# A change to a kernel

A Trainium2 kernel in Tile for eight cores. Each change is traced through the code before it is run; then its result is given, and at the end why.

## The inputs

From the reference program:

~~~python
kernel_name = 'mk_adj_preln_d1_adj_r2_12b02e'
~~~

The reference program's inputs, by name, type and shape, before any split over the cores:

~~~text
x: bfloat16 [8, 1024, 256]
adj: bfloat16 [8, 1024, 1024]
L0_gnn_W1: bfloat16 [512, 256]
L0_gnn_b1: bfloat16 [512]
L0_gnn_gamma: bfloat16 [512]
L0_gnn_beta: bfloat16 [512]
L0_gnn_W2: bfloat16 [256, 512]
L0_gnn_b2: bfloat16 [256]
~~~

## The kernel

This version passes the check below.

~~~python
from concourse import bass, mybir
import concourse.tile as tile
from concourse.masks import make_identity
from concourse.libnrt import get_dma_mask_from_physical, logical_to_physical_core_id, PhysicalAddress
F32 = mybir.dt.float32
BF16 = mybir.dt.bfloat16
I32 = mybir.dt.int32
ACT = mybir.ActivationFunctionType
OP = mybir.AluOpType
ENG = mybir.EngineType
MESH = ("core_a", "core_b", "hbm")
P = 128
KB = 8
D = 256
HID = 512
EPS = 1e-5
TINY = 1.1754944e-38
def input_shard_spec():
    return {"x": (MESH, None, None), "adj": (MESH, None, None)}
def kernel(tc, ins, outs):
    nc = tc.nc
    x, adj = ins["x"], ins["adj"]
    W1, b1 = ins["L0_gnn_W1"], ins["L0_gnn_b1"]
    gamma, beta = ins["L0_gnn_gamma"], ins["L0_gnn_beta"]
    W2, b2 = ins["L0_gnn_W2"], ins["L0_gnn_b2"]
    out = outs[0]
    out_v = out.rearrange("r (k p) d -> p r k d", p=P)
    pe, dve, act, pool = nc.tensor, nc.vector, nc.scalar, nc.gpsimd
    with (
        tc.sbuf_pool(name="sb", bufs=1) as sb,
        tc.sbuf_pool(name="wk", bufs=3) as wk,
        tc.psum_pool(name="ps", bufs=1) as ps,
    ):
        every = [sb.tile([P, 8, D], BF16, name=f"every{k}") for k in range(KB)]
        y = [sb.tile([P, D], BF16, name=f"y{k}") for k in range(KB)]
        x_sb = sb.tile([P, KB, D], BF16, name="x_sb")
        adj_sb = sb.tile([P, KB, 1024], BF16, name="adj_sb")
        x_v = x[0].rearrange("(k p) d -> p k d", p=P)
        adj_v = adj[0].rearrange("(k p) e -> p k e", p=P)
        b1_sb = sb.tile([4, P], BF16, name="b1_sb")
        gamma_b = sb.tile([P, HID], BF16, name="gamma_b")
        w2_sb = sb.tile([P, 2, HID], BF16, name="w2_sb")
        wrow = sb.tile([P, 1024], BF16, name="wrow")
        seed = sb.tile([P, 1024 + HID], BF16, name="seed")
        h0c = sb.tile([P, D], F32, name="h0c")
        beta_b = sb.tile([P, HID], BF16, name="beta_b")
        b2_b = sb.tile([P, D], BF16, name="b2_b")
        ident = sb.tile([P, P], BF16, name="ident")
        ones = sb.tile([P, 1], BF16, name="ones")
        epsc = sb.tile([P, 1], F32, name="epsc")
        junkw = sb.tile([P, 512], BF16, name="junkw")
        h_sb = sb.tile([P, KB, D + 8], BF16, name="h_sb")
        mv = sb.tile([P, KB, 2], F32, name="mv")
        rs = sb.tile([P, KB], F32, name="rs")
        nmr = sb.tile([P, KB], F32, name="nmr")
        H = sb.tile([P, KB, 1024], BF16, name="H")
        HT = sb.tile([P, KB, 1024], BF16, name="HT")
        deg = sb.tile([P, KB], F32, name="deg")
        Be = sb.tile([P, KB], F32, name="Be")
        m1 = sb.tile([P, KB, D], BF16, name="m1")
        Ds = sb.tile([P, KB], F32, name="Ds")
        Dr = sb.tile([P, KB], F32, name="Dr")
        Dn = sb.tile([P, KB], F32, name="Dn")
        Dnh = sb.tile([P, KB], BF16, name="Dnh")
        Dnb = sb.tile([P, 1024], F32, name="Dnb")
        dprod = sb.tile([P, KB, 1024], BF16, name="dprod")
        wmean = sb.tile([P, 2], F32, name="wmean")
        vec = sb.tile([P, 4], F32, name="vec")
        w1t = sb.tile([P, 2, HID], BF16, name="w1t")
        fold = sb.tile([P, 512], F32, name="fold")
        w2g = sb.tile([P, 2, HID], BF16, name="w2g")
        w2n = sb.tile([P, 2, HID], BF16, name="w2n")
        wsum = sb.tile([P, 2], F32, name="wsum")
        w2c = sb.tile([P, 4, D + 16], BF16, name="w2c")
        vcol = sb.tile([P, 2], F32, name="vcol")
        v_dram = tc.dram_tile([D], F32, name="v_dram")
        v_b = sb.tile([P, D], F32, name="v_b")
        base = sb.tile([P, KB, D], F32, name="base")
        xb = sb.tile([P, KB, D], F32, name="xb")
        tT = sb.tile([P, 2, 1024], BF16, name="tT")
        rT = sb.tile([P, 4, 1024], BF16, name="rT")
        r2T = sb.tile([P, 4, 1024], BF16, name="r2T")
        xw2 = sb.tile([P, KB, D], BF16, name="xw2")
        mom = sb.tile([P, KB, 2], F32, name="mom")
        var = sb.tile([P, KB], F32, name="var")
        rstd = sb.tile([P, KB], F32, name="rstd")
        m2 = sb.tile([P, KB, D], BF16, name="m2")
        Hb = lambda k, e: H[:, k, e * P : (e + 1) * P]
        b1c = lambda hb: vec[:, hb : hb + 1]
        def acc(shape, name, dt=F32):
            return ps.tile(shape, dt, name=name, tag="acc", bufs=7)
        def side(shape, name, dt=F32):
            return ps.tile(shape, dt, name=name, tag="side", bufs=1)
        def load(eng, t, src):
            eng.dma_start(out=t, in_=src)
        def bn(k):
            st = wk.tile([P, 6], F32, name="bst")
            dve.bn_stats(st[:], x_sb[:, k, :])
            return st
        def aggr(k, st):
            dve.bn_aggr(mv[:, k, :], st[:])
        def ln_root(lo, hi):
            act.activation(rs[:, lo:hi], mv[:, lo:hi, 1], ACT.Abs_reciprocal_sqrt, bias=epsc[:])
            pool.tensor_scalar(nmr[:, lo:hi], mv[:, lo:hi, 0], -1.0, None, OP.mult)
        def ln_coef(lo, hi):
            pool.tensor_tensor(nmr[:, lo:hi], nmr[:, lo:hi], rs[:, lo:hi], OP.mult)
        def norm_act(k):
            act.activation(h_sb[:, k, 0:D], x_sb[:, k, :], ACT.Relu, bias=nmr[:, k : k + 1], scale=rs[:, k : k + 1])
        def compare(k):
            dve.tensor_scalar(H[:, k, :], adj_sb[:, k, :], 0.0, None, OP.not_equal)
        def spread(t, lo, hi):
            dve.stream_shuffle(t[:].bitcast(I32), seed[:, lo:hi].bitcast(I32), [0] * 32)
        def transpose_load(g):
            c, e = g // 2 * 512, g % 2 * 4
            nc.sync.dma_start_transpose(out=HT[:, e : e + 4, c : c + 512], in_=adj[0, c : c + 512, e * P : (e + 4) * P])
        def transpose_compare(g, i=None):
            c = g // 2 * 512
            for e in [g % 2 * 4 + 2 * j for j in range(2) if i is None or i == j]:
                dve.tensor_scalar(HT[:, e : e + 2, c : c + 512], HT[:, e : e + 2, c : c + 512], 0.0, None, OP.not_equal)
        sps = {}
        def s_row(k):
            for e in range(KB):
                if k == 0:
                    sps[e] = (side if e == KB - 1 else acc)([P, D + 1], "sp")
                pe.matmul(sps[e][:], lhsT=Hb(k, e), rhs=h_sb[:, k, 0 : D + 1], start=k == 0, stop=k == KB - 1)
        def s_out(es):
            for e in es:
                dve.tensor_scalar(deg[:, e : e + 1], sps[e][:, D : D + 1], 1.0, None, OP.max)
            for e in es:
                dve.reciprocal(Be[:, e : e + 1], deg[:, e : e + 1])
            for e in es:
                act.activation(m1[:, e, :], sps[e][:, 0:D], ACT.Copy, scale=Be[:, e : e + 1])
        def d_row(k):
            dve.scalar_tensor_tensor(dprod[:, k, :], H[:, k, :], 1.0, wrow[:], OP.mult, OP.mult, accum_out=Ds[:, k : k + 1])
        def d_prod(eng, k):
            eng.tensor_tensor(dprod[:, k, :], H[:, k, :], wrow[:], OP.mult)
        def d_fold(k):
            pool.tensor_tensor(fold[:], dprod[:, k, 0:512], dprod[:, k, 512:1024], OP.add)
            pool.tensor_tensor(fold[:, 0:D], fold[:, 0:D], fold[:, D : 2 * D], OP.add)
        def d_sum(k):
            act.activation(dprod[:, k, :], dprod[:, k, :], ACT.Copy, accum_out=Ds[:, k : k + 1])
        def dn(ch):
            ks = slice(ch * 4, ch * 4 + 4)
            dve.tensor_scalar(Dr[:, ks], Ds[:, ks], TINY, None, OP.max)
            dve.reciprocal(Dr[:, ks], Dr[:, ks])
            dve.scalar_tensor_tensor(Dn[:, ks], Ds[:, ks], 0.0, Dr[:, ks], OP.is_gt, OP.mult)
            dve.tensor_copy(Dnh[:, ks], Dn[:, ks])
        tps = {}
        def t_mm(ch, db, lo, hi):
            if lo == 0:
                tps[ch, db] = acc([P, 512], "tps")
            for e in range(lo, hi):
                pe.matmul(tps[ch, db][:], lhsT=m1[:, e, db * P : (db + 1) * P], rhs=HT[:, e, ch * 512 : (ch + 1) * 512], start=e == 0, stop=e == KB - 1)
        def t_out(ch, db):
            cs = slice(ch * 512, (ch + 1) * 512)
            dve.tensor_tensor(tT[:, db, cs], tps[ch, db][:], Dnb[:, cs], OP.mult)
        def dn_row(ch):
            dps = side([P, 512], "dps")
            for j in range(4):
                k = ch * 4 + j
                pe.matmul(dps[:, j * P : (j + 1) * P], lhsT=Dnh[:, k : k + 1].to_broadcast([P, P]), rhs=ident[:], start=j == 0, stop=j == 3)
            act.copy(Dnb[:, ch * 512 : (ch + 1) * 512], dps[:])
        def r_group(ch, hb):
            cs = slice(ch * 512, (ch + 1) * 512)
            rps = acc([P, 512], "rps")
            for db in range(2):
                pe.matmul(rps[:], lhsT=w1t[:, db, hb * P : (hb + 1) * P], rhs=tT[:, db, cs], start=db == 0, stop=db == 1)
            act.activation(rT[:, hb, cs], rps[:], ACT.Relu, bias=b1c(hb))
            dve.tensor_tensor(r2T[:, hb, cs], rT[:, hb, cs], rT[:, hb, cs], OP.mult)
        xps = {}
        def xw2_mm(k):
            xps[k] = (side if k == 7 else acc)([P, D + 2], "xps")
            for hb in range(4):
                pe.matmul(xps[k][:, 0 : D + 1], lhsT=rT[:, hb, k * P : (k + 1) * P], rhs=w2c[:, hb, 0 : D + 1], start=hb == 0, stop=False)
        def r2_sum(ch):
            cs = slice(ch * 512, (ch + 1) * 512)
            dve.tensor_tensor(r2T[:, 0:2, cs], r2T[:, 0:2, cs], r2T[:, 2:4, cs], OP.add)
            dve.tensor_tensor(r2T[:, 0, cs], r2T[:, 0, cs], r2T[:, 1, cs], OP.add)
        def xw2_ssq(k):
            pe.matmul(xps[k][:, D + 1 : D + 2], lhsT=r2T[:, 0, k * P : (k + 1) * P], rhs=ones[:], start=False, stop=True)
            dve.tensor_copy(mom[:, k, :], xps[k][:, D : D + 2])
        def norms(ch):
            ks = slice(ch * 4, ch * 4 + 4)
            dve.tensor_tensor(var[:, ks], mom[:, ks, 0], mom[:, ks, 0], OP.mult)
            dve.tensor_tensor(var[:, ks], mom[:, ks, 1], var[:, ks], OP.subtract)
            dve.tensor_scalar(var[:, ks], var[:, ks], 0.0, None, OP.max)
            act.activation(rstd[:, ks], var[:, ks], ACT.Abs_reciprocal_sqrt, bias=epsc[:])
        def xw2_out(k):
            if k % 2 == 0:
                act.activation(xw2[:, k, :], xps[k][:, 0:D], ACT.Copy, scale=rstd[:, k : k + 1])
            else:
                dve.tensor_scalar(xw2[:, k, :], xps[k][:, 0:D], rstd[:, k : k + 1], None, OP.mult)
        mps = {}
        def m_mm(e, lo, hi):
            if lo == 0:
                mps[e] = acc([P, D], "mps")
            for k in range(lo, hi):
                pe.matmul(mps[e][:], lhsT=Hb(k, e), rhs=xw2[:, k, :], start=k == 0, stop=k == KB - 1)
        def m_out(e):
            dve.scalar_tensor_tensor(m2[:, e, :], mps[e][:], Be[:, e : e + 1], v_b[:], OP.mult, OP.add)
        with tc.manual_schedule(engines={ENG.SP, ENG.PE, ENG.DVE, ENG.Activation, ENG.Pool}):
            row = lambda v: v.rearrange("(o d) -> o d", o=1)
            pool.memset(seed[:], 0.0)
            load(nc.sync, x_sb[:, 0:2, :], x_v[:, 0:2, :])
            xl = lambda k: load(nc.sync, x_sb[:, k : k + 2, :], x_v[:, k : k + 2, :])
            al = lambda k: load(nc.sync, adj_sb[:, k, :], adj_v[:, k, :])
            al(0)
            xl(2)
            al(1)
            xl(4)
            al(2)
            al(3)
            al(4)
            xl(6)
            load(nc.sync, seed[0:P:32, 0:1024], adj[0, 0:1, :].to_broadcast([4, 1024]))
            al(5)
            al(6)
            load(nc.sync, seed[0:P:32, 1024:], row(gamma).to_broadcast([4, HID]))
            load(nc.sync, b1_sb[:], b1.rearrange("(a p) -> a p", p=P))
            al(7)
            for g in range(3):
                transpose_load(g)
            load(nc.sync, w2_sb[:], W2.rearrange("(a p) d -> p a d", p=P))
            transpose_load(3)
            nc.sync.dma_start_transpose(out=w1t[:], in_=W1[:, :])
            load(nc.sync, beta_b[:], row(beta).to_broadcast([P, HID]))
            load(nc.sync, b2_b[:], row(b2).to_broadcast([P, D]))
            dve.memset(junkw[:], 0.0)
            dve.memset(epsc[:], EPS)
            act.activation(rstd[:, 0:1], epsc[:], ACT.Abs_reciprocal_sqrt, bias=epsc[:])
            make_identity(nc, ident[:])
            pool.memset(h_sb[:, :, D : D + 1], 1.0)
            pool.memset(ones[:], 1.0 / HID)
            pool.memset(w2c[:, :, D : D + 1], 1.0 / HID)
            def warm(n):
                wps = side([P, 512], "wps")
                for i in range(n):
                    pe.matmul(wps[:], lhsT=junkw[:, 0:P], rhs=junkw[:], start=True, stop=True)
            warm(8)
            def ln(lo, hi):
                st = [bn(k) for k in range(lo, hi)]
                for k in range(lo, hi):
                    aggr(k, st[k - lo])
                ln_root(lo, hi)
                ln_coef(lo, hi)
            aggr(0, bn(0))
            act.activation(rs[:, 0:1], mv[:, 0:1, 1], ACT.Abs_reciprocal_sqrt, bias=epsc[:])
            dve.tensor_scalar(h0c[:], x_sb[:, 0, :], mv[:, 0, 0:1], None, OP.subtract)
            compare(0)
            act.activation(h_sb[:, 0, 0:D], h0c[:], ACT.Relu, scale=rs[:, 0:1])
            s_row(0)
            ln(1, 3)
            compare(1)
            norm_act(1)
            s_row(1)
            norm_act(2)
            ln(3, 5)
            compare(2)
            s_row(2)
            norm_act(3)
            norm_act(4)
            ln(5, 6)
            compare(3)
            s_row(3)
            norm_act(5)
            compare(4)
            s_row(4)
            ln(6, 8)
            compare(5)
            spread(wrow, 0, 1024)
            s_row(5)
            norm_act(6)
            norm_act(7)
            compare(6)
            s_row(6)
            d_prod(dve, 0)
            d_sum(0)
            compare(7)
            s_row(7)
            for k in range(4, KB):
                d_prod(pool, k)
            d_fold(7)
            d_prod(dve, 1)
            s_out((0, 1))
            s_out((2, 3))
            transpose_compare(0, 0)
            transpose_compare(0, 1)
            s_out((4, 5))
            s_out((6, 7))
            d_row(2)
            d_sum(1)
            d_sum(4)
            transpose_compare(1)
            d_row(3)
            d_sum(5)
            transpose_compare(2)
            dn(0)
            spread(gamma_b, 1024, 1024 + HID)
            for a in range(2):
                dve.scalar_tensor_tensor(w2g[:, a, :], w2_sb[:, a, :], 1.0, gamma_b[:], OP.mult, OP.mult, accum_out=wsum[:, a : a + 1])
            dve.tensor_scalar(wmean[:], wsum[:], 1.0 / HID, None, OP.mult)
            transpose_compare(3)
            t_mm(0, 0, 0, 4)
            t_mm(0, 1, 0, 4)
            t_mm(0, 0, 4, 8)
            t_mm(0, 1, 4, 8)
            t_mm(1, 0, 0, 4)
            dn_row(0)
            t_mm(1, 1, 0, 4)
            vps = acc([P, 4], "vps", BF16)
            pe.transpose(vps[:], b1_sb[:], ident[0:4, 0:4])
            t_out(0, 0)
            t_out(0, 1)
            d_sum(6)
            act.activation(fold[:, 0:D], fold[:, 0:D], ACT.Copy, accum_out=Ds[:, 7:8])
            act.copy(vec[:], vps[:])
            dn(1)
            for a in range(2):
                dve.tensor_scalar(w2n[:, a, :], w2g[:, a, :], wmean[:, a : a + 1], None, OP.subtract)
                nc.sync.dma_start_transpose(out=w2c[:, :, a * P : (a + 1) * P], in_=w2n[:, a, :])
            t_mm(1, 0, 4, 8)
            t_mm(1, 1, 4, 8)
            vprod = []
            for a in range(2):
                t = sb.tile([P, HID], F32, name=f"vprod{a}")
                pool.tensor_tensor(t[:], w2_sb[:, a, :], beta_b[:], OP.mult)
                vprod.append(t)
            pool.tensor_tensor(xb[:], x_sb[:], b2_b[:].unsqueeze(1).to_broadcast([P, KB, D]), OP.add)
            pool.tensor_tensor(base[:], xb[:], h_sb[:, :, 0:D], OP.add)
            r_group(0, 0)
            r_group(0, 1)
            dn_row(1)
            t_out(1, 0)
            t_out(1, 1)
            r_group(0, 2)
            r_group(0, 3)
            r2_sum(0)
            for hb in range(4):
                r_group(1, hb)
            r2_sum(1)
            for a in range(2):
                act.activation(vprod[a][:], vprod[a][:], ACT.Copy, accum_out=vcol[:, a : a + 1])
            nc.sync.dma_start(out=v_dram[:].rearrange("(a p) -> p a", p=P), in_=vcol[:])
            nc.sync.dma_start(out=v_b[:], in_=row(v_dram).to_broadcast([P, D]))
            for ch in range(2):
                for k in range(ch * 4, ch * 4 + 4):
                    xw2_mm(k)
                for k in range(ch * 4, ch * 4 + 4):
                    xw2_ssq(k)
                norms(ch)
                for k in range(ch * 4, ch * 4 + 4):
                    xw2_out(k)
            for e in range(4):
                m_mm(e, 0, 4)
            for e in range(4):
                m_mm(e, 4, 8)
                m_out(e)
            for e in range(4, KB):
                m_mm(e, 0, KB)
                m_out(e)
            for k in range(KB):
                yps = acc([P, D], "yps")
                for e in range(KB):
                    pe.matmul(yps[:], lhsT=HT[:, e, k * P : (k + 1) * P], rhs=m2[:, e, :], start=e == 0, stop=e == KB - 1)
                dve.scalar_tensor_tensor(y[k][:], yps[:], Dn[:, k : k + 1], base[:, k, :], OP.mult, OP.add)
        with tc.collective(replica_groups=[list(range(8))], shared_outs=[t[:] for t in every], sems=KB) as cc:
            for arm in tc.SwitchCoreId([ENG.Pool, ENG.SP], n=256):
                rank = arm.logical % 8
                src = int(arm) % 128
                dst = logical_to_physical_core_id(arm.logical - rank, arm.node_id_4, trn_type="TRN2")
                if rank == 0:
                    cc.wait_entry_barrier(synchronizes=[t[:] for t in every])
                    inc = 0
                    for r in range(1, 8):
                        other = logical_to_physical_core_id(arm.logical + r, arm.node_id_4, trn_type="TRN2")
                        inc += get_dma_mask_from_physical(other, dst).bit_count()
                    for k in range(2):
                        nc.sync.dma_start(out=out_v[:, 0, k, :], in_=y[k][:])
                    for k in range(KB):
                        if k >= 2:
                            nc.sync.dma_start(out=out_v[:, 0, k, :], in_=y[k][:])
                        cc.wait_inc(cc.sems[k], inc, acquire=[every[k][:]])
                        nc.sync.dma_start(out=out_v[:, 1:8, k, :], in_=every[k][:, 1:8, :])
                else:
                    pa = PhysicalAddress.from_phys(dst, node_id=arm.node_id_4)
                    mask = get_dma_mask_from_physical(src, dst)
                    for k in range(KB):
                        cc.remote_dma(
                            every[k][:, rank, :], y[k][:], remote_sem=cc.sems[k],
                            pid=pa.pnc, routing_id=pa.rid, dma_engine_mask=mask,
                        )
~~~

## The check

Each version is built for the chip and then run in the instruction-level simulator with its race detector on. The run must end, and the outputs must be finite and agree with the reference within bounds. A version can fail by a data race, a semaphore race, a deadlock, NaN or inf, wrong values, a read of memory that it has not written, or a refusal by the build. The simulator fills memory that was never written with NaN and refuses most reads of bytes that still belong to an earlier tile. Tile gives a tile its slot at its first write; tiles of one tag take their slots in the order in which the code first writes them, while other ready work may be reordered; a deadlock over slots is found when the kernel is built.

## Change 1, to the kernel above

~~~diff
--- before.py
+++ after.py
@@ -41,8 +41,9 @@
         gamma_b = sb.tile([P, HID], BF16, name="gamma_b")
         w2_sb = sb.tile([P, 2, HID], BF16, name="w2_sb")
         wrow = sb.tile([P, 1024], BF16, name="wrow")
-        seed = sb.tile([P, 1024 + HID], BF16, name="seed")
-        h0c = sb.tile([P, D], F32, name="h0c")
+        seed = sb.tile([P, HID], BF16, name="seed")
+        sel = sb.tile([P, P], BF16, name="sel")
+        hc = sb.tile([P, 2, D], F32, name="hc")
         beta_b = sb.tile([P, HID], BF16, name="beta_b")
         b2_b = sb.tile([P, D], BF16, name="b2_b")
         ident = sb.tile([P, P], BF16, name="ident")
@@ -99,17 +100,26 @@
             return st
         def aggr(k, st):
             dve.bn_aggr(mv[:, k, :], st[:])
-        def ln_root(lo, hi):
+        def root(lo, hi):
             act.activation(rs[:, lo:hi], mv[:, lo:hi, 1], ACT.Abs_reciprocal_sqrt, bias=epsc[:])
-            pool.tensor_scalar(nmr[:, lo:hi], mv[:, lo:hi, 0], -1.0, None, OP.mult)
-        def ln_coef(lo, hi):
-            pool.tensor_tensor(nmr[:, lo:hi], nmr[:, lo:hi], rs[:, lo:hi], OP.mult)
+        def coef(lo, hi):
+            dve.scalar_tensor_tensor(nmr[:, lo:hi], mv[:, lo:hi, 0], -1.0, rs[:, lo:hi], OP.mult, OP.mult)
+        def center(k):
+            dve.tensor_scalar(hc[:, k, :], x_sb[:, k, :], mv[:, k, 0:1], None, OP.subtract)
+        def norm_centered(k):
+            act.activation(h_sb[:, k, 0:D], hc[:, k, :], ACT.Relu, scale=rs[:, k : k + 1])
         def norm_act(k):
             act.activation(h_sb[:, k, 0:D], x_sb[:, k, :], ACT.Relu, bias=nmr[:, k : k + 1], scale=rs[:, k : k + 1])
         def compare(k):
             dve.tensor_scalar(H[:, k, :], adj_sb[:, k, :], 0.0, None, OP.not_equal)
-        def spread(t, lo, hi):
-            dve.stream_shuffle(t[:].bitcast(I32), seed[:, lo:hi].bitcast(I32), [0] * 32)
+        def gamma_bcast():
+            dve.stream_shuffle(gamma_b[:].bitcast(I32), seed[:].bitcast(I32), [0] * 32)
+        wbs = {}
+        def wrow_mm(i):
+            wbs[i] = (acc if i else side)([P, 512], "wbs")
+            pe.matmul(wbs[i][:], lhsT=sel[:], rhs=adj_sb[:, 0, i * 512 : (i + 1) * 512], start=True, stop=True)
+        def wrow_out(i):
+            act.copy(wrow[:, i * 512 : (i + 1) * 512], wbs[i][:])
         def transpose_load(g):
             c, e = g // 2 * 512, g % 2 * 4
             nc.sync.dma_start_transpose(out=HT[:, e : e + 4, c : c + 512], in_=adj[0, c : c + 512, e * P : (e + 4) * P])
@@ -118,8 +128,8 @@
             for e in [g % 2 * 4 + 2 * j for j in range(2) if i is None or i == j]:
                 dve.tensor_scalar(HT[:, e : e + 2, c : c + 512], HT[:, e : e + 2, c : c + 512], 0.0, None, OP.not_equal)
         sps = {}
-        def s_row(k):
-            for e in range(KB):
+        def s_row(k, es=range(KB)):
+            for e in es:
                 if k == 0:
                     sps[e] = (side if e == KB - 1 else acc)([P, D + 1], "sp")
                 pe.matmul(sps[e][:], lhsT=Hb(k, e), rhs=h_sb[:, k, 0 : D + 1], start=k == 0, stop=k == KB - 1)
@@ -143,8 +153,8 @@
             ks = slice(ch * 4, ch * 4 + 4)
             dve.tensor_scalar(Dr[:, ks], Ds[:, ks], TINY, None, OP.max)
             dve.reciprocal(Dr[:, ks], Dr[:, ks])
+            dve.scalar_tensor_tensor(Dnh[:, ks], Ds[:, ks], 0.0, Dr[:, ks], OP.is_gt, OP.mult)
             dve.scalar_tensor_tensor(Dn[:, ks], Ds[:, ks], 0.0, Dr[:, ks], OP.is_gt, OP.mult)
-            dve.tensor_copy(Dnh[:, ks], Dn[:, ks])
         tps = {}
         def t_mm(ch, db, lo, hi):
             if lo == 0:
@@ -212,10 +222,9 @@
             al(3)
             al(4)
             xl(6)
-            load(nc.sync, seed[0:P:32, 0:1024], adj[0, 0:1, :].to_broadcast([4, 1024]))
             al(5)
             al(6)
-            load(nc.sync, seed[0:P:32, 1024:], row(gamma).to_broadcast([4, HID]))
+            load(nc.sync, seed[0:P:32, :], row(gamma).to_broadcast([4, HID]))
             load(nc.sync, b1_sb[:], b1.rearrange("(a p) -> a p", p=P))
             al(7)
             for g in range(3):
@@ -228,6 +237,8 @@
             dve.memset(junkw[:], 0.0)
             dve.memset(epsc[:], EPS)
             act.activation(rstd[:, 0:1], epsc[:], ACT.Abs_reciprocal_sqrt, bias=epsc[:])
+            pool.memset(sel[:], 0.0)
+            pool.memset(sel[0:1, :], 1.0)
             make_identity(nc, ident[:])
             pool.memset(h_sb[:, :, D : D + 1], 1.0)
             pool.memset(ones[:], 1.0 / HID)
@@ -236,66 +247,85 @@
                 wps = side([P, 512], "wps")
                 for i in range(n):
                     pe.matmul(wps[:], lhsT=junkw[:, 0:P], rhs=junkw[:], start=True, stop=True)
-            warm(8)
-            def ln(lo, hi):
-                st = [bn(k) for k in range(lo, hi)]
-                for k in range(lo, hi):
-                    aggr(k, st[k - lo])
-                ln_root(lo, hi)
-                ln_coef(lo, hi)
+            warm(6)
+            wrow_mm(0)
+            wrow_mm(1)
             aggr(0, bn(0))
-            act.activation(rs[:, 0:1], mv[:, 0:1, 1], ACT.Abs_reciprocal_sqrt, bias=epsc[:])
-            dve.tensor_scalar(h0c[:], x_sb[:, 0, :], mv[:, 0, 0:1], None, OP.subtract)
+            root(0, 1)
+            center(0)
             compare(0)
-            act.activation(h_sb[:, 0, 0:D], h0c[:], ACT.Relu, scale=rs[:, 0:1])
-            s_row(0)
-            ln(1, 3)
+            norm_centered(0)
+            wrow_out(0)
+            st = [None, bn(1), bn(2)]
+            aggr(1, st[1])
+            aggr(2, st[2])
+            root(1, 3)
+            center(1)
+            norm_centered(1)
             compare(1)
-            norm_act(1)
-            s_row(1)
+            coef(2, 3)
+            wrow_out(1)
+            s_row(0, range(6))
+            s_row(1, range(6))
+            s_row(0, (6, 7))
+            s_row(1, (6, 7))
             norm_act(2)
-            ln(3, 5)
+            st3 = bn(3)
             compare(2)
             s_row(2)
+            aggr(3, st3)
+            root(3, 4)
+            st4 = bn(4)
+            coef(3, 4)
             norm_act(3)
-            norm_act(4)
-            ln(5, 6)
+            aggr(4, st4)
+            root(4, 5)
             compare(3)
             s_row(3)
-            norm_act(5)
+            coef(4, 5)
+            norm_act(4)
+            st5 = bn(5)
             compare(4)
             s_row(4)
-            ln(6, 8)
+            aggr(5, st5)
+            root(5, 6)
+            st6 = bn(6)
+            coef(5, 6)
+            norm_act(5)
+            st7 = bn(7)
+            aggr(6, st6)
+            aggr(7, st7)
+            root(6, 8)
             compare(5)
-            spread(wrow, 0, 1024)
             s_row(5)
+            coef(6, 8)
             norm_act(6)
             norm_act(7)
+            d_prod(dve, 1)
             compare(6)
             s_row(6)
-            d_prod(dve, 0)
-            d_sum(0)
             compare(7)
             s_row(7)
+            d_prod(pool, 0)
+            d_sum(0)
             for k in range(4, KB):
                 d_prod(pool, k)
             d_fold(7)
-            d_prod(dve, 1)
+            d_prod(dve, 2)
+            gamma_bcast()
             s_out((0, 1))
+            transpose_compare(0, 0)
             s_out((2, 3))
-            transpose_compare(0, 0)
             transpose_compare(0, 1)
             s_out((4, 5))
             s_out((6, 7))
-            d_row(2)
-            d_sum(1)
-            d_sum(4)
             transpose_compare(1)
             d_row(3)
-            d_sum(5)
+            d_sum(1)
+            d_sum(2)
             transpose_compare(2)
             dn(0)
-            spread(gamma_b, 1024, 1024 + HID)
+            d_sum(4)
             for a in range(2):
                 dve.scalar_tensor_tensor(w2g[:, a, :], w2_sb[:, a, :], 1.0, gamma_b[:], OP.mult, OP.mult, accum_out=wsum[:, a : a + 1])
             dve.tensor_scalar(wmean[:], wsum[:], 1.0 / HID, None, OP.mult)
@@ -309,15 +339,16 @@
             t_mm(1, 1, 0, 4)
             vps = acc([P, 4], "vps", BF16)
             pe.transpose(vps[:], b1_sb[:], ident[0:4, 0:4])
-            t_out(0, 0)
-            t_out(0, 1)
+            for a in range(2):
+                pool.tensor_scalar(w2n[:, a, :], w2g[:, a, :], wmean[:, a : a + 1], None, OP.subtract)
+                nc.sync.dma_start_transpose(out=w2c[:, :, a * P : (a + 1) * P], in_=w2n[:, a, :])
+            d_sum(5)
             d_sum(6)
             act.activation(fold[:, 0:D], fold[:, 0:D], ACT.Copy, accum_out=Ds[:, 7:8])
             act.copy(vec[:], vps[:])
+            t_out(0, 0)
+            t_out(0, 1)
             dn(1)
-            for a in range(2):
-                dve.tensor_scalar(w2n[:, a, :], w2g[:, a, :], wmean[:, a : a + 1], None, OP.subtract)
-                nc.sync.dma_start_transpose(out=w2c[:, :, a * P : (a + 1) * P], in_=w2n[:, a, :])
             t_mm(1, 0, 4, 8)
             t_mm(1, 1, 4, 8)
             vprod = []
@@ -328,8 +359,8 @@
             pool.tensor_tensor(xb[:], x_sb[:], b2_b[:].unsqueeze(1).to_broadcast([P, KB, D]), OP.add)
             pool.tensor_tensor(base[:], xb[:], h_sb[:, :, 0:D], OP.add)
             r_group(0, 0)
+            dn_row(1)
             r_group(0, 1)
-            dn_row(1)
             t_out(1, 0)
             t_out(1, 1)
             r_group(0, 2)
~~~

### Trace

1. The diff, hunk by hunk.
 - Tiles: `seed` shrinks to [128,512] bf16, `sel` [128,128] bf16 is new, and `h0c` becomes `hc` [128,2,256] fp32.
 - Helpers: `ln_root`/`ln_coef` become `root`, `coef` (on DVE), `center` and `norm_centered`. `spread` becomes `gamma_bcast`. `wrow_mm`/`wrow_out` use PSUM tags side and acc.
 - `s_row` takes a column list.
 - `dn` writes `Dnh` directly.
 - Loads: the adj part of the seed load goes, and the gamma load moves to column 0.
 - Two `sel` memsets are added on Pool.
 - The first phase is reordered, and `warm` drops from 8 to 6.
 - Row sums: k=0 moves to Pool, k=2 becomes `d_prod` plus `d_sum`, and the `d_sum` calls are reordered.
 - `w2n` moves to Pool, earlier, with its two transposes. `t_out(0,*)` moves later.
 - `dn_row(1)` moves before `r_group(0, 1)`.

2. Space. `seed` gives back 2048 bytes per partition, `hc` adds 1024 and `sel` adds 256. The net is 768 bytes less, so SBUF cannot overflow. PSUM stays at 7+1 banks. A `wbs` tile is 512 fp32, exactly one 2 KiB bank, the limit that the Trainium skill's PSUM page gives for one matmul output.

3. Does the new `wrow` hold the same row? Previously `adj[0, 0:1, :]` was spread to all partitions. Now `lhsT=sel[:]` has ones in partition 0 and zeros elsewhere, and `rhs=adj_sb[:, 0, i * 512 : (i + 1) * 512]`. By `"(k p) e -> p k e"`, partition 0 at k=0 is row 0. Output row m is the sum over p of sel[p,m]·adj[p], which is adj row 0 for every m. The other terms are zero times finite loaded values. A bf16 value times 1.0 in fp32, copied back to bf16, is exact. i=0 and i=1 cover columns 0–511 and 512–1023.

4. Who writes the operands of step 3? `pool.memset(sel[:], 0.0)` and then `pool.memset(sel[0:1, :], 1.0)` precede `wrow_mm(0)` in code, and the overlap is tracked by tile. `al(0)` writes all of `adj_sb[:, 0, :]`. `compare(0)` writes H and leaves `adj_sb` intact. The reader is PE, the evacuation is ScalarE from PSUM, and both are legal.

5. PSUM slots, by first write. Side: `wps`, then wbs[0], which needs only PE's warm matmuls done. Acc: wbs[1] takes one slot, and sps[0]..sps[5] take the other six, so all seven are full. Next is sps[6] in `s_row(0, (6, 7))`. Could it wait on something behind itself? It needs wbs[1] free, whose last reader `wrow_out(1)` stands before `s_row(0, range(6))`. sps[7] takes side and needs `wrow_out(0)`, which comes earlier still.

 After the activation on `epsc[:]` into `rstd[:, 0:1]`, ScalarE's order up to there is root(0,1), norm 0, wrow_out(0), root(1,3), norm 1, wrow_out(1). Its inputs are DVE statistics and the two early matmuls, and none depends on a later PE instruction. No cycle forms. Had `s_row(0)` issued all eight columns before `wrow_out(1)` in code, it would have been one; the split avoids that.

6. Accumulation in the split. Per bank the sequence for columns 0–5 is k=0 (start), k=1, k=2 and so on. For 6 and 7 it is k=0, k=1 from `s_row(0, (6, 7))` and `s_row(1, (6, 7))`, then `s_row(2)`. Each column owns a bank, so one start does not clear another's bits. `start=k == 0` is first in each bank, and k=7 stops. sps[6] exists before `s_row(1, (6, 7))` uses it.

7. LayerNorm coverage.
 - `mv` is written by aggr 0,1,2,3,4,5,6,7.
 - `rs` is written by root (0,1),(1,3),(3,4),(4,5),(5,6),(6,8), which is all eight.
 - `nmr` is written by coef (2,3),(3,4),(4,5),(5,6),(6,8). Columns 0 and 1 are not written.

 Does anything read `nmr` 0 or 1? `norm_act` runs for 2..7 only; rows 0 and 1 use `norm_centered` with `hc[:, k, :]`, k in {0,1}, each after its `center`. `coef` computes (mean·−1)·rs, the same product as before. Relu(rs·(x−mean)) matches too.

8. `bst` has three slots. The first writes and reads run bn0, aggr0, bn1, bn2, aggr1, aggr2, bn3, aggr3, bn4, aggr4, bn5, aggr5, bn6, bn7, aggr6, aggr7 on one engine. At most two are live. bn3 reuses a slot whose aggr came before.

9. Waits between DVE and ScalarE in this phase. DVE's `coef(5, 6)` waits for root(5,6). That sits behind `norm_act(4)`, which needs `coef(4, 5)`, already earlier on DVE. The same holds for (6,8): root(6,8) follows `norm_act(5)`, fed by `coef(5, 6)`. Every read points back in program order. Each `s_row(k)` follows its `compare(k)` and norm: k=5, for example, follows `norm_act(5)` and `compare(5)`.

10. Row sums. `dprod` writers: k=0 Pool, 1 DVE, 2 DVE, 3 `d_row`, 4–7 Pool. `Ds` writers: `d_sum(0)`, `d_sum(1)`, `d_sum(2)`, `d_row(3)`, all before `dn(0)`. Then `d_sum(4)`, `d_sum(5)`, `d_sum(6)` and the fold into column 7, all before `dn(1)`. Is any k missing or doubled? The old `d_prod(dve, 0)`, `d_row(2)` and `d_sum(0)` are removed or replaced once each, so the count is eight. `d_fold(7)` follows Pool's product for 7.

11. `dn`: `Dnh` is now the bf16 output of the same `scalar_tensor_tensor` that makes `Dn`. Both read `Ds` and `Dr`, and neither is overwritten between. One rounding of the same fp32 value gives what the copy gave. There is no accumulator output, so no low-precision sum.

12. Gamma. `seed` is zeroed, then partitions 0, 32, 64 and 96 receive gamma in columns 0–511. The shuffle copies each quadrant's first partition; as int32 both sides are 256 wide. It reads after the load in code and before `w2g` uses `gamma_b`.

13. `w2n` on Pool: `w2g`, `wmean` and `w2n` are all SBUF, and the scalar is a [128,1] fp32 pointer. PSUM is not touched, the one memory that the Trainium skill's GPSIMD page bars. `wmean` is written by DVE earlier in code. Both transposes stay on the SP queue, like all earlier ones, so two transpose streams do not arise. They write `w2c` columns 0–255, and column 256 is the old memset; `xw2_mm` reads afterwards.

14. The middle phase. The `dn_row(0)` copy to `Dnb` precedes `t_out(0, *)`. On ScalarE, `d_sum(5)`, `d_sum(6)`, the fold and `vec` sit between that copy and r_group's Relu; each has inputs produced earlier. On acc, tps ×4, `vps`, rps(0,0) and rps(0,1) make seven. rps(0,2) needs a free slot, and tps(0,0) is freed by `t_out(0, 0)` earlier. rps(1,0) needs one too, and by then tps(1,0) is also freed, by `t_out(1, 0)` earlier. `dn_row(1)` takes side after dps 0's copy; its Dnh comes from `dn(1)`, already placed. Its copy fills `Dnb` 512–1023 before `t_out(1, 0)`. xps[7] on side follows that copy.

15. Names: `spread`, `ln`, `ln_root`, `ln_coef` and `h0c` have no remaining use. `st`, `st3`..`st7` are defined before their aggr calls. The collective tail is untouched.

16. Weighing. No fault was met. The riskiest new access is sps[6] reusing the bank of wbs[1] with all seven acc slots taken; `wrow_out(1)` ahead of `s_row(0, range(6))` closes it. The next is the unwritten `nmr` columns 0–1, closed by `norm_centered(1)`. The forecast is that the version passes, with a small remainder for a builder rule on the Pool pointer-scalar form.

Verdict before the run: it passes the check (chance of passing: 90 in 100).

### Result

The version passed the check.

## Why change 1 passed

A near version read memory that it had not written, or went out of bounds:

~~~text
concourse.bass_interp.WorkerFailure: Worker process crashed during simulation: 1 (exit code 1), 2 (exit code 1), 3 (exit code 1), 4 (exit code 1), 5 (exit code 1), 6 (exit code 1), 7 (exit code 1), 8 (exit code 1)
Worker 1 raised RuntimeError: Attempt to read data for sbuf tensor seed_125 (id: 28) accessed memory that's partially uninitialized
(The other workers' errors are in this exception's `raised`, and on stderr.)
~~~

From that version to this one (the hunks that bear on the fault; 6 others are left out):

~~~diff
--- before.py
+++ after.py
@@ -42,6 +42,7 @@
         w2_sb = sb.tile([P, 2, HID], BF16, name="w2_sb")
         wrow = sb.tile([P, 1024], BF16, name="wrow")
-        seed = sb.tile([P, 1024 + HID], BF16, name="seed")
-        h0c = sb.tile([P, D], F32, name="h0c")
+        seed = sb.tile([P, HID], BF16, name="seed")
+        sel = sb.tile([P, P], BF16, name="sel")
+        hc = sb.tile([P, 2, D], F32, name="hc")
         beta_b = sb.tile([P, HID], BF16, name="beta_b")
         b2_b = sb.tile([P, D], BF16, name="b2_b")
@@ -100,15 +101,24 @@
         def aggr(k, st):
             dve.bn_aggr(mv[:, k, :], st[:])
-        def ln_root(lo, hi):
+        def root(lo, hi):
             act.activation(rs[:, lo:hi], mv[:, lo:hi, 1], ACT.Abs_reciprocal_sqrt, bias=epsc[:])
-            pool.tensor_scalar(nmr[:, lo:hi], mv[:, lo:hi, 0], -1.0, None, OP.mult)
-        def ln_coef(lo, hi):
-            pool.tensor_tensor(nmr[:, lo:hi], nmr[:, lo:hi], rs[:, lo:hi], OP.mult)
+        def coef(lo, hi):
+            dve.scalar_tensor_tensor(nmr[:, lo:hi], mv[:, lo:hi, 0], -1.0, rs[:, lo:hi], OP.mult, OP.mult)
+        def center(k):
+            dve.tensor_scalar(hc[:, k, :], x_sb[:, k, :], mv[:, k, 0:1], None, OP.subtract)
+        def norm_centered(k):
+            act.activation(h_sb[:, k, 0:D], hc[:, k, :], ACT.Relu, scale=rs[:, k : k + 1])
         def norm_act(k):
             act.activation(h_sb[:, k, 0:D], x_sb[:, k, :], ACT.Relu, bias=nmr[:, k : k + 1], scale=rs[:, k : k + 1])
         def compare(k):
             dve.tensor_scalar(H[:, k, :], adj_sb[:, k, :], 0.0, None, OP.not_equal)
-        def spread(t, lo, hi):
-            dve.stream_shuffle(t[:].bitcast(I32), seed[:, lo:hi].bitcast(I32), [0] * 32)
+        def gamma_bcast():
+            dve.stream_shuffle(gamma_b[:].bitcast(I32), seed[:].bitcast(I32), [0] * 32)
+        wbs = {}
+        def wrow_mm(i):
+            wbs[i] = (acc if i else side)([P, 512], "wbs")
+            pe.matmul(wbs[i][:], lhsT=sel[:], rhs=adj_sb[:, 0, i * 512 : (i + 1) * 512], start=True, stop=True)
+        def wrow_out(i):
+            act.copy(wrow[:, i * 512 : (i + 1) * 512], wbs[i][:])
         def transpose_load(g):
             c, e = g // 2 * 512, g % 2 * 4
@@ -201,4 +211,5 @@
         with tc.manual_schedule(engines={ENG.SP, ENG.PE, ENG.DVE, ENG.Activation, ENG.Pool}):
             row = lambda v: v.rearrange("(o d) -> o d", o=1)
+            pool.memset(seed[:], 0.0)
             load(nc.sync, x_sb[:, 0:2, :], x_v[:, 0:2, :])
             xl = lambda k: load(nc.sync, x_sb[:, k : k + 2, :], x_v[:, k : k + 2, :])
@@ -212,8 +223,7 @@
             al(4)
             xl(6)
-            load(nc.sync, seed[0:P:32, 0:1024], adj[0, 0:1, :].to_broadcast([4, 1024]))
             al(5)
             al(6)
-            load(nc.sync, seed[0:P:32, 1024:], row(gamma).to_broadcast([4, HID]))
+            load(nc.sync, seed[0:P:32, :], row(gamma).to_broadcast([4, HID]))
             load(nc.sync, b1_sb[:], b1.rearrange("(a p) -> a p", p=P))
             al(7)
~~~

The quadrant broadcast through `seed` is where this could most easily have broken. `load(nc.sync, seed[0:P:32, :], row(gamma).to_broadcast([4, HID]))` writes only 4 of the 128 partitions. `gamma_bcast` then shuffles `seed[:]`, all 128, although its mask `[0] * 32` appears to pick only the first partition of each quadrant. For this shuffle, reading a partition never written is a fault under the check, whether or not its value is used. `pool.memset(seed[:], 0.0)`, which change 1 leaves in place, writes all 128 partitions of the tile, now 512 columns, before the load.

The near version has the same shuffle and strided loads but not that memset. Its message names `seed_125` as "partially uninitialized". The read is likely `spread(wrow, 0, 1024)`, the first shuffle in that code; the message names the tensor only.

The change also drops one of the two shuffles. `wrow` now comes from a matmul with `sel`, and both `pool.memset(sel[:], 0.0)` and `pool.memset(sel[0:1, :], 1.0)` write it before `wrow_mm(0)`. In PSUM, `wbs[1]` plus `sps[0]` to `sps[5]` fill the seven acc slots; `wrow_out(1)` frees one for `sps[6]`.

On a chip. No chip run of this version is shown, and a pass in the simulator leaves that open.

The trace in hindsight. The forecast was right. Step 12 carries the deciding fact, "`seed` is zeroed", without saying that 124 partitions get no other write.

Step 5 is false where it says an unsplit `s_row(0)` before `wrow_out(1)` "would have been" a cycle, and "the split avoids that". Both halves of `s_row(0)` stand after `wrow_out(1)`, so the split avoids nothing there. By the step's own list, nothing ahead of `wrow_out(1)` on ScalarE needs a later PE instruction, so the printed dependencies give no cycle either way (not run).

The other counts hold: 768 bytes less in SBUF, at most two live `bst` tiles, eight `Ds` columns. The run settles the doubt about the Pool pointer-scalar form: the build took it.

To carry over. When a tile is filled by a DMA into a few strided partitions and then shuffled whole, check that a full write such as a memset still covers every partition read, including after the tile is resized.
